# A change to a kernel

A Trainium2 kernel in raw Bass. Each change is traced through the code before it is run; then its result is given, and at the end why.

## The inputs

From the reference program:

~~~python
kernel_name = 'mk_decoder_postln_d1_seqx_r2_754a04'
~~~

The reference program's inputs, by name, type and shape:

~~~text
x: float32 [4, 2048, 512]
ctx_1024: float32 [4, 154, 512]
fside_1x16xSxS2_0: float32 [1, 16, 2048, 154]
L0_attn_Wq: float32 [512, 512]
L0_attn_Wk: float32 [512, 512]
L0_attn_fc1_w: float32 [16, 1]
L0_attn_fc1_b: float32 [16]
L0_attn_fc2_w: float32 [512, 16]
L0_attn_fc2_b: float32 [512]
L0_xattn_w_out: float32 [512, 512]
L0_ffn_W_in: float32 [512, 2048]
L0_ffn_b_in: float32 [2048]
L0_ffn_W_out: float32 [2048, 512]
L0_ffn_b_out: float32 [512]
~~~

## The kernel

This version passes the check below. Parts that the changes do not touch are left out, as marked.

~~~python
import numpy as np
import concourse.bass as bass
from concourse import mybir
from collections import namedtuple
from contextlib import ExitStack
F32 = mybir.dt.float32
F16 = mybir.dt.float16
BF16 = mybir.dt.bfloat16
ALU = mybir.AluOpType
ACT = mybir.ActivationFunctionType
AX = mybir.AxisListType
RMAX = bass.bass_isa.ReduceOp.max
P = 128
BATCH, SEQ, DIM = 4, 2048, 512
KEYS = 154
HEADS = 16
HD = DIM // HEADS
INNER = 16
FF = 2048
KC = DIM // P
BLK = 512
EPS = 1e-5
FC2_ROWS = 6 * (INNER + 1)
# ... lines 24 to 30 stand in the diff
def self_attention_stage(nc, x_rows, x_cols, wq_cols, wk_cols, fc1_w, fc1_b, fc2_stack, fc2_select,
                         rope_cos, rope_sin, causal_bias, identity, key_stack, key_blocks, ks_dram, kb_dram, x1_rows, bias_rows, b_rows, rows_in,
                         block, sems):
    BLOCKS = SEQ // BLK
    SCORE_SCALE = float(DIM) ** -0.5
# ... lines 36 to 38 left out
    OVERFLOW = float(np.finfo(np.float32).max) * YSCALE ** 2
    JOBS = 2 * KC
    BF16_MAX = (2.0 - 2.0 ** -7) * 2.0 ** 127
    with ExitStack() as ctx:
        def sb(name, shape, dt):
            return ctx.enter_context(nc.sbuf_tensor(name, shape, dt))
        def sem(name):
            return sems.enter_context(nc.semaphore(name))
        w_hi = sb("w_hi", [P, 2, KC, DIM], F16)
        w_lo = sb("w_lo", [P, 2, KC, DIM], F16)
        cos_sb = sb("cos_sb", [P, 2, SEQ], BF16)
        sin_sb = sb("sin_sb", [P, 2, SEQ], BF16)
        xc = sb("xc", [P, 2, KC, BLK], F32)
        x_hi = sb("x_hi", [P, 2, KC, BLK], F16)
        x_lo = sb("x_lo", [P, 2, KC, BLK], F16)
        raw = sb("raw", [P, 2, KC, BLK], BF16)
        rope_t = sb("rope_t", [P, 4, 2, BLK], BF16)
# ... lines 56 to 67 left out
        qT = sb("qT", [P, 2, KC, BLK], BF16)
        exp_out = sb("exp_out", [P, 2, 1024], BF16)
        part = sb("part", [P, 2, 4, 2], F32)
# ... lines 71 to 73 left out
        hT = sb("hT", [FC2_ROWS, BLK], BF16)
# ... lines 75 to 88 left out
        ps_proj = [ctx.enter_context(nc.psum_tensor(f"ps_proj{i}", [P, BLK], F32)) for i in range(2)]
        ps_s = [ctx.enter_context(nc.psum_tensor(f"ps_s{i}", [P, 1024], F32)) for i in range(2)]
        ps_h = ctx.enter_context(nc.psum_tensor("ps_h", [P, 512], F32))
# ... lines 92 to 114 left out
        exp_done = sem("exp_done")
# ... lines 116 to 138 left out
        def at(b, j, off):
            return b + (j + off) // BLOCKS, (j + off) % BLOCKS
        def inside(b, j):
            return not isinstance(b, int) or 0 <= b * BLOCKS + j < NBLOCKS
# ... lines 143 to 156 left out
        def _(sp):
            sp.dma_start(w_stage[:, 0], wk_cols.rearrange("(c p) o -> p c o", p=P)).then_inc(weights_in[0], 16)
            sp.dma_start(xc[:, 0], x_cols[0, :, 0:BLK].rearrange("(c p) t -> p c t", p=P)).then_inc(xc_in[0], 16)
            sp.dma_start(w_stage[:, 1], wq_cols.rearrange("(c p) o -> p c o", p=P)).then_inc(weights_in[1], 16)
            sp.dma_start(xc[:, 1], x_cols[0, :, BLK:2 * BLK].rearrange("(c p) t -> p c t", p=P)).then_inc(xc_in[1], 16)
# ... lines 162 to 175 left out
        def _(pool):
# ... lines 177 to 184 left out
            pool.dma_start(fc1_wb[:, 0:INNER], fc1_w.rearrange("d a -> a d").to_broadcast([P, INNER])).then_inc(consts_in, 16)
            pool.dma_start(fc1_bb[:, 0:INNER], fc1_b.rearrange("(a d) -> a d", a=1).to_broadcast([P, INNER])).then_inc(consts_in, 16)
# ... lines 187 to 202 left out
            def split_keys(b, j):
# ... lines 204 to 214 left out
                pool.tensor_tensor(ks16[HD:2 * HD, :], ks_stage[HD:2 * HD, :], ks16[HD:2 * HD, :],
                                   ALU.subtract).then_inc(key_low, 1)
# ... lines 217 to 232 left out
        def _(act):
# ... lines 234 to 242 left out
            def exps(b, j, lo, hi):
                if not inside(b, j):
                    return
                for s in [s for s, piece in enumerate(PIECES) if piece[0] // 4 == j][lo:hi]:
# ... lines 247 to 250 left out
                    if counts(b * NPIECE + s - 1):
                        act.wait_ge(exp_done, b * NPIECE + s - 1)
                    act.activation(exp_out[:, s % 2, 0:w], ps_s[s % 2][:, 0:w], ACT.Exp, scale=SCORE_SCALE,
                                   accum_out=part[:, j % 2, i % 4, k0 // 1024:k0 // 1024 + 1]).then_inc(exp_done, 1)
            def attn_relu(b, j):
# ... lines 256 to 261 left out
                act.activation(hT[:, :], ps_h16[0:FC2_ROWS, 0:BLK], ACT.Copy).then_inc(hT_ready, 1)
# ... lines 263 to 273 left out
            def scale_rows(b, j):
# ... lines 275 to 280 left out
                act.activation(xs[:], xr[:, j % 2], ACT.Copy, scale=YSCALE).then_inc(xs_ready, 1)
# ... lines 282 to 298 left out
        def _(dve):
            dve.memset(fc1_wb[:], 0.0).then_inc(consts_set, 1)
            dve.memset(fc1_bb[:], 1.0).then_inc(consts_set, 1)
            def split_weights(m):
                dve.wait_ge(weights_in[m], 16)
                dve.tensor_scalar(w_hi[:, m], w_stage[:, m], WSCALE, None, ALU.mult).then_inc(w_hi_ready, 1)
                dve.wait_ge(w_hi_ready, m + 1)
                dve.scalar_tensor_tensor(out=w_lo[:, m].rearrange("p c o -> p (c o)"),
                                         in0=w_stage[:, m].rearrange("p c o -> p (c o)"), scalar=WSCALE,
                                         in1=w_hi[:, m].rearrange("p c o -> p (c o)"),
                                         op0=ALU.mult, op1=ALU.subtract).then_inc(w_lo_ready, 1)
            def split(b, j):
# ... lines 311 to 318 left out
                dve.tensor_tensor(x_lo[:, j % 2], xc[:, j % 2], x_hi[:, j % 2], ALU.subtract).then_inc(x_lo_ready, 1)
            def rope_parts(b, j, m):
# ... lines 321 to 330 left out
                for q, (a, t) in enumerate(((x_1, cos_b), (x_2, sin_b), (x_2, cos_b), (x_1, sin_b))):
                    dve.tensor_tensor(rope_t[:, q], a, t, ALU.mult).then_inc(rope_products, 1)
            def rope_sums(b, j, m):
# ... lines 334 to 346 left out
                dve.tensor_tensor(dst[:, 0:2, :], rope_t[:, 0], rope_t[:, 1], ALU.subtract).then_inc(rope_half, 1)
# ... lines 348 to 350 left out
            def first_layer(b, j):
# ... lines 352 to 354 left out
                dve.wait_ge(exp_done, b * NPIECE + done_after[j])
                if counts(n):
                    dve.wait_ge(pre_step, 9 * n)
                if j < 2:
                    dve.tensor_copy(o_sum[:], part[:, j % 2, :, 0]).then_inc(o_ready, 1)
                else:
                    dve.tensor_tensor(o_sum[:], part[:, j % 2, :, 0], part[:, j % 2, :, 1], ALU.add).then_inc(o_ready, 1)
                dve.wait_ge(o_ready, n + 1)
                for t in range(4):
                    dve.scalar_tensor_tensor(out=pre[:, t, :], in0=fc1_wb[:], scalar=o_sum[:, t:t + 1],
                                             in1=fc1_bb[:], op0=ALU.mult, op1=ALU.add).then_inc(pre_step, 1)
# ... lines 366 to 371 left out
                dve.tensor_copy(h_parts[:, :, 0:3 * R].rearrange("p t (a r) -> p t a r", r=R),
                                pre[:, :, None, :].to_broadcast([P, 4, 3, R])).then_inc(pre_step, 1)
                dve.wait_ge(pre_step, 9 * n + 6)
                dve.tensor_tensor(pre[:], pre[:], h_parts[:, :, 0:R], ALU.subtract).then_inc(pre_step, 1)
                dve.wait_ge(pre_step, 9 * n + 7)
                dve.tensor_copy(h_parts[:, :, 3 * R:5 * R].rearrange("p t (a r) -> p t a r", r=R),
                                pre[:, :, None, :].to_broadcast([P, 4, 2, R])).then_inc(pre_step, 1)
                dve.wait_ge(pre_step, 9 * n + 8)
                dve.tensor_tensor(h_parts[:, :, 5 * R:6 * R], pre[:], h_parts[:, :, 3 * R:4 * R],
                                  ALU.subtract).then_inc(pre_step, 1)
            def residual(b, j):
# ... lines 383 to 388 left out
                for t in range(4):
# ... lines 390 to 394 left out
                    dve.tensor_scalar(stats[:, 1, t:t + 1], stats[:, 0, t:t + 1], -1.0 / DIM, None,
                                      ALU.mult).then_inc(mean_ready, 1)
# ... lines 397 to 402 left out
            def variance(b, j):
# ... lines 404 to 409 left out
                dve.tensor_scalar(finite[:], stats[:, 2, :], OVERFLOW, 1.0 / YSCALE, ALU.is_le,
                                  ALU.mult).then_inc(finite_ready, 1)
                dve.tensor_scalar(var[:], stats[:, 2, :], OVERFLOW, 1.0 / (DIM * YSCALE ** 2), ALU.min,
                                  ALU.mult).then_inc(ssq_capped, 1)
                dve.wait_ge(ssq_capped, n + 1)
                dve.tensor_scalar(var[:], var[:], EPS, None, ALU.add).then_inc(var_ready, 1)
            def normalise(b, j):
                if not inside(b, j):
                    return
                n = b * BLOCKS + j
                dve.wait_ge(rstd_ready, n + 1)
                dve.wait_ge(finite_ready, n + 1)
                dve.tensor_tensor(stats[:, 3, :], stats[:, 3, :], finite[:], ALU.mult).then_inc(scale_ready, 1)
                dve.wait_ge(scale_ready, n + 1)
                if counts(16 * (b * 2 + j // 2)):
                    dve.wait_ge(x1_out[j % 2], 16 * (b * 2 + j // 2))
                for t in range(4):
                    dve.tensor_scalar(x1[:, j % 2, t, :], y[:, j % 2, t, :], stats[:, 3, t:t + 1],
                                      None, ALU.mult).then_inc(x1_ready, 1)
# ... lines 429 to 433 left out
            def split_second_layer():
                dve.tensor_scalar(fc2_f[:], fc2_f[:], YSCALE, None, ALU.mult).then_inc(operands_ready, 1)
# ... lines 436 to 438 left out
                dve.tensor_scalar(fc2_sum[:], fc2_part[:], fc2_pick[:, 0:1], None, ALU.mult).then_inc(operands_ready, 1)
                dve.tensor_tensor(fc2_f[:], fc2_f[:], fc2_part[:], ALU.subtract).then_inc(operands_ready, 1)
# ... lines 441 to 443 left out
                dve.scalar_tensor_tensor(out=fc2_sum[:], in0=fc2_part[:], scalar=fc2_pick[:, 1:2], in1=fc2_sum[:],
                                         op0=ALU.mult, op1=ALU.add).then_inc(operands_ready, 1)
                dve.tensor_tensor(fc2_f[:], fc2_f[:], fc2_part[:], ALU.subtract).then_inc(operands_ready, 1)
                dve.wait_ge(operands_ready, 8)
                dve.scalar_tensor_tensor(out=fc2_sb[:], in0=fc2_f[:], scalar=fc2_pick[:, 2:3], in1=fc2_sum[:],
                                         op0=ALU.mult, op1=ALU.add).then_inc(operands_ready, 1)
# ... lines 450 to 464 left out
        def _(pe):
            def project(b, j, m, o):
# ... lines 467 to 477 left out
                for s, (w, x_, c) in enumerate(terms):
                    mm = pe.matmul(ps_proj[job % 2][:], w[:, m, c, o * P:(o + 1) * P], x_[:, j % 2, c, :],
                                   start=(s == 0), stop=(s == len(terms) - 1))
                mm.then_inc(proj_done, 1)
            def scores(b, j, lo, hi):
# ... lines 483 to 486 left out
                for s, (i, k0, w) in [(s, piece) for s, piece in enumerate(PIECES) if piece[0] // 4 == j][lo:hi]:
                    if counts(b * NPIECE + s - 1):
                        pe.wait_ge(exp_done, b * NPIECE + s - 1)
                    for h in range(0, w, BLK):
                        wh = min(BLK, w - h)
                        out = ps_s[s % 2][:, h:h + wh]
                        for c in range(KC):
# ... lines 494 to 496 left out
                            mm = pe.matmul(out, qT[:, j % 2, c, (i % 4) * P:(i % 4 + 1) * P],
                                           kT[:, c, k0 + h:k0 + h + wh], start=(c == 0), stop=(c == KC - 1))
                    mm.then_inc(scores_ready, 1)
            def transpose_pre(b, j):
# ... lines 501 to 506 left out
                for t in range(4):
                    mm = pe.transpose(ps_h16[0:FC2_ROWS, t * P:(t + 1) * P], h_parts[:, t, :], ident_bf[:])
                mm.then_inc(pre_T, 1)
# ... lines 510 to 535 left out
    return SelfAttentionDone(x1_out=x1_out, ks_out=ks_out, kb_out=kb_out, proj_done=proj_done, raw_ready=raw_ready,
                             rope_ready=rope_ready, exp_done=exp_done, hT_ready=hT_ready, y_ready=y_ready,
                             scores_ready=scores_ready, a_ready=a_ready, blocks=NBLOCKS, jobs=NBLOCKS * JOBS,
                             pieces=BATCH * NPIECE)
def cross_attention_stage(nc, x1_rows, ks_dram, kb_dram, v_main, v_tail, bias_rows, bias_main, bias_tail,
                          w_out, identity, x2_rows, amax_x, b_rows, rows_in, block, done):
    UNITS = BATCH * SEQ // BLK
    BLOCKS = SEQ // BLK
    SCALE = float(HD) ** -0.5
    WSCALE = 64.0
    with ExitStack() as ctx:
        def sb(name, shape, dt):
            return ctx.enter_context(nc.sbuf_tensor(name, shape, dt))
        def sem(name):
            return ctx.enter_context(nc.semaphore(name))
# ... lines 551 to 553 left out
        ident_h = sb("ident_h", [P, P], F16)
        kb = sb("kb", [P, 2, HEADS * KEYS], F16)
        ks = sb("ks", [STACK, 2, HEADS, KPAD], F16)
        x1t = sb("x1t", [P, 2, DIM], F32)
        stack = sb("stack", [P, 2, HEADS, P], F16)
        q16 = sb("q16", [P, 2, DIM], F16)
        q_heads = sb("q_heads", [P, 2, DIM], F16)
        qs = sb("qs", [P, 2, HEADS, BLK], F16)
# ... lines 562 to 577 stand in the diff
        bn = sb("bn", [P, 2, 6], F32)
        bn_spacer = sb("bn_spacer", [P, 1], F32)
        mv = sb("mv", [P, 2, 2], F32)
        vare = sb("vare", [P, 2], F32)
        rstd = sb("rstd", [P, 2], F32)
        x2t = sb("x2t", [P, 2, DIM], F32)
        amax_t = sb("amax_t", [P, 2], F32)
        amax_run = sb("amax_run", [P, 1], F32)
        spacer = sb("spacer", [P, 1], F32)
        ps_m = [ctx.enter_context(nc.psum_tensor(f"ps_m{i}", [P, 512], F32)) for i in range(2)]
# ... lines 588 to 595 stand in the diff
        wo_in = sem("wo_in")
        half_set = sem("half_set")
        ident_ready = sem("ident_ready")
        x1_in = pair("x1_in")
# ... lines 600 to 602 left out
        v_in = pair("v_in")
        bt_in = [sem(f"bt_in{g}") for g in range(GROUPS)]
        q16_ready = sem("q16_ready")
        high_ready = sem("q_high_ready")
        low_ready = sem("q_low_ready")
        qT_in = pair("qT_in")
        mx_done = sem("mx_done")
        mx_ready = sem("mx_ready")
        st_in = pair("st_in")
# ... lines 612 to 625 stand in the diff
        mv_ready = sem("mv_ready")
        vare_ready = sem("vare_ready")
        rstd_ready = sem("rstd_ready2")
        x2_ready = sem("x2_ready")
# ... lines 630 to 632 left out
        def at(n, i, off):
            return n + (i + off) // 4, (i + off) % 4
        def inside(n, i):
            return not isinstance(n, int) or 0 <= 4 * n + i < QUARTERS
# ... lines 637 to 645 left out
        def over_spans(eng, quarter):
            for q in range(-8, 16):
                quarter(q // 16, q // 4 % 4, q % 4)
            for s in range(1, UNITS // BATCH - 1):
                for b in range(BATCH):
# ... lines 651 to 657 left out
        def first(n):
            return isinstance(n, int) and n == 0
# ... lines 660 to 662 left out
        def _(sp):
# ... lines 664 to 709 left out
            def load_ks(b, e):
                rows = ks_dram[b].rearrange("r (h k) -> r h k", h=HEADS)
                sp.dma_start(ks[0:3 * HD, e], rows[0:3 * HD]).then_inc(ks_in[e], 16)
                sp.dma_start(ks[3 * HD:STACK, e], rows[3 * HD:STACK]).then_inc(ks_in[e], 16)
            def load_v(b, e):
                sp.dma_start(vm[:, e], v_main[b]).then_inc(v_in[e], 16)
                sp.dma_start(vt[:, e], v_tail[b]).then_inc(v_in[e], 16)
# ... lines 717 to 725 left out
            def quarter(s, b, i):
# ... lines 727 to 752 left out
                if isinstance(s, int) and n >= UNITS:
                    return
                if i == 0 and not (isinstance(s, int) and n >= UNITS - 2):
                    sp.wait_ge(mx_done, 32 * (n + 1))
# ... lines 757 to 763 stand in the diff
                    sp.wait_ge(biased, 5 * (4 * n + i))
                    load_bias(s + 1, i - 1)
                if not first(n) and b == 0 and i == 0:
                    sp.wait_ge(biased, 20 * n)
                    load_bias(s, GROUPS - 1)
            for q in range(-8, QUARTERS + 9):
                quarter(q // 16, q // 4 % 4, q % 4)
# ... lines 771 to 776 stand in the diff
            def low_half(s, b, t):
                if not inside(4 * s + b, t):
                    return
                tile = 4 * (4 * s + b) + t
                pool.wait_ge(q16_ready, tile + 1)
                if not (isinstance(tile, int) and tile < 2):
                    pool.wait_ge(st_in[t % 2], 16 * (2 * (4 * s + b) + t // 2))
                pool.tensor_tensor(stack[:, t % 2, :, 2 * HD:3 * HD],
# ... lines 785 to 797 stand in the diff
                tile = 4 * (4 * s + b) + t
                pool.wait_ge(vare_ready, tile + 1)
                pool.tensor_tensor(rstd[:, t % 2:t % 2 + 1], vare[:, t % 2:t % 2 + 1], minus_half[:],
                                   ALU.pow).then_inc(rstd_ready, 1)
            def finish(s, b, t):
# ... lines 803 to 810 left out
                pool.tensor_tensor(spacer[:], minus_half[:], minus_half[:], ALU.mult)
                pool.tensor_scalar(x2t[:, e], y[:, e], mv[:, e, 0:1], rstd[:, e:e + 1],
                                   ALU.subtract, ALU.mult).then_inc(x2_ready, 1)
# ... lines 814 to 817 left out
            def quarter(s, b, i):
# ... lines 819 to 823 left out
                if isinstance(s, int) and not 0 <= n < 4 * (UNITS // BATCH - 1):
# ... lines 825 to 835 left out
        def _(act):
            def token_half(nu, t):
# ... lines 838 to 844 left out
                act.activation(q16[:, t % 2], x1t[:, t % 2], ACT.Copy).then_inc(q16_ready, 1)
            def stack_halves(nu, t):
# ... lines 847 to 851 left out
                x = x1t[:, t % 2].rearrange("p (h d) -> p h d", d=HD)
                act.activation(stack[:, t % 2, :, 0:HD], x, ACT.Copy)
                act.activation(stack[:, t % 2, :, HD:2 * HD], x, ACT.Copy).then_inc(high_ready, 1)
            def weights(n, g, k):
                if not inside(n, g):
                    return
# ... lines 858 to 887 stand in the diff
                token_half(*at(n, i, 7))
            over_quarters(act, quarter)
        @block.vector
        def _(dve):
            def maximum(nu, t, k):
# ... lines 893 to 898 left out
                dve.tensor_reduce(stack[:, t % 2, 2 * k:2 * k + 2, 3 * HD], ps_m[k % 2][:, 0:2 * KEYS].rearrange(
                    "p (h k) -> p h k", h=2), AX.X, ALU.max, negate=True).then_inc(mx_ready, 1)
            def add_bias(n, g, k):
# ... lines 902 to 905 left out
                if first(n) and g == 0 and k == 0:
# ... lines 907 to 909 left out
                    dve.wait_ge(done.kb_out, 16 * done.blocks)
                if k == 0:
                    dve.wait_ge(bt_in[g], 32 * (n // 4 + 1))
                if not (isinstance(at, int) and at < 4):
# ... lines 914 to 934 stand in the diff
                tile = 4 * nu + t
                s = t % 2
                dve.wait_ge(w_done, tile + 1)
                dve.wait_ge(xres_in[s], 16 * (2 * nu + t // 2 + 1))
                if not (isinstance(tile, int) and tile < 2):
                    dve.wait_ge(x2_ready, tile - 1)
                dve.scalar_tensor_tensor(out=y[:, s], in0=ps_w[:], scalar=1.0 / WSCALE, in1=xres[:, s],
                                         op0=ALU.mult, op1=ALU.add).then_inc(y_ready, 1)
# ... lines 943 to 952 left out
            dve.tensor_copy(ident_h[:], ident_f[:]).then_inc(ident_ready, 1)
# ... lines 954 to 970 left out
            def split_w_out():
                dve.wait_ge(wo_in, 32)
                for half, stage in enumerate((y, x2t)):
                    dve.tensor_scalar(wo_hi[:, 2 * half:2 * half + 2], stage[:], WSCALE, None,
                                      ALU.mult).then_inc(wo_ready, 1)
                for half, stage in enumerate((y, x2t)):
                    dve.wait_ge(wo_ready, half + 1)
                    dve.scalar_tensor_tensor(out=wo_lo[:, 2 * half:2 * half + 2].rearrange("p c n -> p (c n)"),
                                             in0=stage[:].rearrange("p c n -> p (c n)"), scalar=WSCALE,
                                             in1=wo_hi[:, 2 * half:2 * half + 2].rearrange("p c n -> p (c n)"),
                                             op0=ALU.mult, op1=ALU.subtract).then_inc(wo_ready, 1)
                dve.wait_ge(wo_ready, 4)
            dve.memset(amax_run[:], 0.0).then_inc(amax_set, 1)
            def quarter(n, i, e):
                if first(n) and i == 3:
                    split_w_out()
                for k in range(8):
# ... lines 988 to 999 stand in the diff
                        running_max(*at(n, i, -8))
            over_quarters(dve, quarter)
        @block.tensor
        def _(pe):
            def max_pair(nu, t, eu, k):
# ... lines 1005 to 1007 left out
                if k == 0:
                    pe.wait_ge(qT_in[t % 2], 16 * (2 * nu + t // 2 + 1))
                    pe.wait_ge(kb_in[eu], 16 * (nu // 2 + 1))
# ... lines 1011 to 1014 left out
                pe.matmul(out, q_heads[:, t % 2, (k // 2) * P:(k // 2 + 1) * P],
                          kb[:, eu, 2 * k * KEYS:(2 * k + 2) * KEYS], start=True, stop=False)
                pe.matmul(out, ident_h[:], b_rows[:, t, 2 * k:2 * k + 2, :],
                          start=False, stop=True).then_inc(mx_done, 1)
            def logits(n, e, g, k):
# ... lines 1020 to 1022 left out
                if first(n) and g == 0 and k == 0:
                    pe.wait_ge(done.exp_done, done.pieces)
# ... lines 1025 to 1033 left out
                if k == 0:
                    for j in range(4):
                        mm = pe.matmul(out[KTAIL * j:KTAIL * (j + 1), :], ks[:, e, 4 * g + j, P:KPAD],
                                       qs[0:STACK, e, 4 * g + j, :], start=True, stop=True)
                else:
# ... lines 1039 to 1083 stand in the diff
                        pe.wait_ge(y_ready, tile)
                for a, w in ((0, wo_hi), (1, wo_hi), (0, wo_lo)):
                    mm = pe.matmul(ps_w[:], combT[:, eu, a, c, t * P:(t + 1) * P], w[:, c, :],
                                   start=(c == 0 and a == 0 and w is wo_hi), stop=(c == KC - 1 and w is wo_lo))
                if c == KC - 1:
                    mm.then_inc(w_done, 1)
# ... lines 1090 to 1092 left out
            def quarter(n, i, e):
                group = (*at(n, i, -1), (e + (i - 1) // 4) % 2)
                tile = (*at(n, i, -6), (e + (i - 6) // 4) % 2)
                for k in range(8):
# ... lines 1097 to 1106 stand in the diff
def feed_forward_stage(nc, x2_rows, amax_x, w_in_rows, b_in, w_out_rows, b_out, identity, hidden, resid, out):
    NBLK = BATCH * SEQ // BLK
    FC = FF // P
    FG = FC // 4
# ... lines 1111 to 1114 left out
    with ExitStack() as outer:
        def keep(name, shape, dt):
            return outer.enter_context(nc.sbuf_tensor(name, shape, dt))
        w2 = keep("w2", [P, FC, DIM], F16)
# ... lines 1119 to 1122 left out
        hT = keep("hT4", [P, FG, 4, BLK], F32)
        hT_in = [outer.enter_context(nc.semaphore(f"hT_in{g}")) for g in range(FG)]
        with ExitStack() as ctx:
            def sb(name, shape, dt):
                return ctx.enter_context(nc.sbuf_tensor(name, shape, dt))
            def sem(name):
                return ctx.enter_context(nc.semaphore(name))
# ... lines 1130 to 1132 left out
            ident_h = sb("ident_h3", [P, P], F16)
            b_in_sb = sb("b_in_sb", [P, FC], F32)
            w_stage = sb("w_stage3", [P, FG, 4, DIM], F32)
            w_int = sb("w_int", [P, 2, 4, DIM], F16)
# ... lines 1137 to 1144 left out
            w1 = sb("w1", [P, KC, FF], F16)
# ... lines 1146 to 1149 left out
            x_hi = sb("x_hi3", [P, 2, 4, DIM], F16)
            x_lo = sb("x_lo3", [P, 2, 4, DIM], F16)
            xT = sb("xT", [P, 2, 2, 4, KC, P], F16)
            h = sb("h", [P, FG, 4, BLK], F32)
            amax_t = sb("amax_t3", [P, 1], F32)
            amax_run = sb("amax_run3", [P, 1], F32)
            ps_t = [ctx.enter_context(nc.psum_tensor(f"ps_t3{i}", [P, 512], F32)) for i in range(2)]
            ps_h = [ctx.enter_context(nc.psum_tensor(f"ps_h3{i}", [P, BLK], F32)) for i in range(4)]
# ... lines 1158 to 1187 left out
            def _(sp):
                def turn(n, e):
                    if not (isinstance(n, int) and n < 2):
                        sp.wait_ge(h_done, 16 * (n - 1))
                    for a, (half, ready) in enumerate(((x_hi, x_hi_ready), (x_lo, x_lo_ready))):
                        sp.wait_ge(ready, n + 1)
                        sp.dma_start_transpose(xT[:, e, a].rearrange("p t c r -> p (t c) r"),
                                               half[:, e].rearrange("p t d -> p (t d)")).then_inc(xT_in[e], 16)
# ... lines 1196 to 1198 left out
                sp.dma_start(b_out_sb[:], b_out.rearrange("(a d) -> a d", a=1).to_broadcast([P, DIM])).then_inc(b_out_in, 16)
# ... lines 1200 to 1223 left out
            def _(pool):
                pool.wait_ge(ax_in, 16)
                pool.partition_all_reduce(ax_all[:], ax[:], P, RMAX).then_inc(reduced, 1)
                for g in range(FG):
                    s = g % FG
                    pool.wait_ge(w_scaled, g + 1)
                    for c in range(4):
                        pool.tensor_scalar(w_stage[:, s, c, :], w_stage[:, s, c, :], w_scale[:, s, c:c + 1], ROUND,
                                           ALU.mult, ALU.add).then_inc(w_shifted, 1)
# ... lines 1233 to 1265 left out
            def _(act):
                def copy_weights(g, c):
                    k = 4 * g + c
                    act.wait_ge(wT_done, k + 1)
                    act.activation(w1[:, :, k * P:(k + 1) * P],
                                   ps_t[k % 2][:, :].bitcast(F16)[:, 0:KC * P].rearrange("p (c t) -> p c t", t=P),
                                   ACT.Copy).then_inc(wT_ready, 1)
# ... lines 1273 to 1298 left out
            def _(dve):
                dve.memset(amax_run[:], 0.0).then_inc(h_run, 1)
                dve.wait_ge(consts_in, 32)
                dve.tensor_copy(ident_h[:], ident_f[:]).then_inc(ident_ready, 1)
                def weight_scales(g):
# ... lines 1304 to 1310 left out
                    dve.reciprocal(w_scale[:, s], am).then_inc(amax_ready, 1)
                    dve.wait_ge(amax_ready, 3 * g + 3)
                    dve.tensor_scalar(w_scale[:, s], w_scale[:, s], W_MAX, None, ALU.mult).then_inc(w_scaled, 1)
                def round_w_in(g):
# ... lines 1315 to 1317 left out
                    dve.tensor_scalar(w_int[:, g % 2], w_stage[:, g], ROUND, None, ALU.subtract).then_inc(w_int_ready, 1)
                def quantise_w_out(i):
# ... lines 1320 to 1323 left out
                    for c in range(4):
                        dve.tensor_scalar(w_stage[:, s, c, :], w_stage[:, s, c, :], w_scale[:, s, c:c + 1], ROUND,
                                          ALU.mult, ALU.add).then_inc(w2_shifted, 1)
                    dve.wait_ge(w2_shifted, 4 * i + 4)
                    dve.tensor_scalar(w2[:, 4 * i:4 * i + 4, :], w_stage[:, s], ROUND, None,
                                      ALU.subtract).then_inc(w_int_ready, 1)
                def split(n, e):
# ... lines 1331 to 1334 left out
                    dve.tensor_scalar(x_int[:], xb[:, e], x_scale[:], ROUND, ALU.mult, ALU.add).then_inc(x_shifted, 1)
# ... lines 1336 to 1341 left out
                    dve.tensor_scalar(x_hi[:, e], x_int[:], ROUND, None, ALU.subtract).then_inc(x_hi_ready, 1)
                    dve.wait_ge(x_hi_ready, n + 1)
                    dve.scalar_tensor_tensor(out=x_lo[:, e].rearrange("p t d -> p (t d)"),
                                             in0=x_int[:].rearrange("p t d -> p (t d)"), scalar=ROUND,
                                             in1=x_hi[:, e].rearrange("p t d -> p (t d)"),
                                             op0=ALU.subtract, op1=ALU.subtract).then_inc(x_lo_ready, 1)
# ... lines 1348 to 1355 left out
                def x_scales():
# ... lines 1357 to 1359 left out
                    dve.reciprocal(x_scale[:], ax_all[:]).then_inc(scale_step, 1)
                    dve.wait_ge(scale_step, 2)
                    dve.tensor_scalar(x_scale[:], x_scale[:], A_MAX, None, ALU.mult).then_inc(scale_step, 1)
                    dve.wait_ge(scale_step, 3)
                def unit_scales(g):
                    dve.wait_ge(amax_ready, 3 * g + 2)
                    dve.tensor_scalar(col_scale[:, 4 * g:4 * g + 4], amax1[:, 4 * g:4 * g + 4], ax_all[:],
                                      1.0 / (A_MAX * W_MAX), ALU.mult, ALU.mult).then_inc(scale_step, 1)
# ... lines 1368 to 1398 left out
                dve.reciprocal(w2_rec[:], w2_max[:]).then_inc(w2_step, 1)
                dve.wait_ge(w2_step, 2)
                dve.tensor_scalar(row_scale[:], amax2[:], w2_rec[:], None, ALU.mult).then_inc(w2_step, 1)
            @block.tensor
            def _(pe):
                def transpose_weights(k):
# ... lines 1405 to 1410 left out
                    for c in range(KC):
                        mm = pe.transpose(ps_t[k % 2][:, :].bitcast(F16)[:, c * P:(c + 1) * P],
                                          w_int[:, (k // 4) % 2, k % 4, c * P:(c + 1) * P], ident_h[:])
                    mm.then_inc(wT_done, 1)
# ... lines 1415 to 1418 left out
                def blk(n, e):
# ... lines 1420 to 1423 left out
                    for f in range(FC):
# ... lines 1425 to 1430 left out
                        for a in range(2):
                            for c in range(KC):
                                mm = pe.matmul(ps_h[f % 4][:], w1[:, c, f * P:(f + 1) * P], xT[:, e, a, :, c, :],
                                               start=(a == 0 and c == 0), stop=(a == 1 and c == KC - 1))
                        mm.then_inc(h_done, 1)
# ... lines 1436 to 1445 left out
        with ExitStack() as ctx:
            def sb(name, shape, dt):
                return ctx.enter_context(nc.sbuf_tensor(name, shape, dt))
            def sem(name):
                return ctx.enter_context(nc.semaphore(name))
# ... lines 1451 to 1467 left out
            ps = [ctx.enter_context(nc.psum_tensor(f"ps4{i}", [P, DIM], F32)) for i in range(4)]
# ... lines 1469 to 1528 left out
            def _(act):
# ... lines 1530 to 1536 left out
                def high(n, e, g):
# ... lines 1538 to 1541 left out
                    act.activation(g_hi[:, e, 4 * g:4 * g + 4, :], g32[:, g], ACT.Copy).then_inc(hi_ready, 1)
# ... lines 1543 to 1560 left out
            def _(dve):
# ... lines 1562 to 1564 left out
                dve.reciprocal(h_scale[:], amax_h[:]).then_inc(scale_step, 1)
                dve.wait_ge(scale_step, 2)
                dve.tensor_scalar(h_scale[:], h_scale[:], A_MAX, None, ALU.mult).then_inc(scale_step, 1)
                dve.tensor_scalar(o_scale[:], amax_h[:], 1.0 / A_MAX, None, ALU.mult).then_inc(scale_step, 1)
                dve.wait_ge(scale_step, 4)
                dve.tensor_scalar(w2_max[:], w2_max[:], 1.0 / W_MAX, None, ALU.mult).then_inc(scale_step, 1)
                dve.wait_ge(scale_step, 5)
                dve.tensor_tensor(o_scale[:], o_scale[:], w2_max[:], ALU.mult).then_inc(scale_step, 1)
# ... lines 1573 to 1580 left out
                def low(n, e, g):
# ... lines 1582 to 1585 left out
                    dve.tensor_tensor(g_lo[:, e, 4 * g:4 * g + 4, :], g32[:, g], g_hi[:, e, 4 * g:4 * g + 4, :],
                                      ALU.subtract).then_inc(lo_ready, 1)
                def residual(n, t):
# ... lines 1589 to 1594 left out
                    dve.scalar_tensor_tensor(out=y[:, s], in0=ps[t][:], scalar=o_scale[:], in1=xrb[:, s],
                                             op0=ALU.mult, op1=ALU.add).then_inc(y_ready, 1)
# ... lines 1597 to 1603 left out
                def finish(n, t):
# ... lines 1605 to 1609 left out
                    dve.tensor_scalar(o[:, s], y[:, s], mv[:, s, 0:1], rstd[:, s:s + 1],
                                      ALU.subtract, ALU.mult).then_inc(out_ready, 1)
# ... lines 1612 to 1632 left out
            def _(pe):
                def blk(n, e):
                    for t in range(4):
                        if not (isinstance(n, int) and n == 0):
                            pe.wait_ge(y_ready, 4 * n + t - 3)
                        for f in range(FC):
                            if t == 0 and f % 4 == 0:
                                pe.wait_ge(lo_ready, 4 * n + f // 4 + 1)
                            for a, g in enumerate((g_hi, g_lo)):
                                mm = pe.matmul(ps[t][:], g[:, e, f, t * P:(t + 1) * P], w2[:, f, :],
                                               start=(f == 0 and a == 0), stop=(f == FC - 1 and a == 1))
                        mm.then_inc(o_done, 1)
# ... lines 1645 to 1651 left out
def build(nc, x_rows, x_cols, wq_cols, wk_cols, fc1_w, fc1_b, fc2_stack, fc2_select, rope_cos, rope_sin, causal_bias,
          identity, key_stack, key_blocks, v_main, v_tail, bias_rows, bias_main, bias_tail, w_out,
          w_in_rows, b_in, w_out_rows, b_out, out):
    x1_rows = nc.dram_tensor("x1_rows", (BATCH, SEQ, DIM), F32).ap()
    x2_rows = nc.dram_tensor("x2_rows", (BATCH, SEQ, DIM), F32).ap()
    ks_dram = nc.dram_tensor("ks_dram", (BATCH, STACK, HEADS * KPAD), F16).ap()
    kb_dram = nc.dram_tensor("kb_dram", (BATCH, P, HEADS * KEYS), F16).ap()
    amax_x = nc.dram_tensor("amax_x", (P, 1), F32).ap()
    hidden = nc.dram_tensor("hidden", (BATCH * SEQ // BLK, 4, P, 4, BLK), F32).ap()
    resid = nc.dram_tensor("resid", (BATCH * SEQ // BLK, P, 4, DIM), F32).ap()
    with nc.Block() as block, ExitStack() as sems:
        rows_in = [sems.enter_context(nc.semaphore(f"rows_in{t}")) for t in range(4)]
        b_rows = sems.enter_context(nc.sbuf_tensor("b_rows", [P, 4, HEADS, KEYS], F16, side="right"))
# ... lines 1665 to 1667 left out
        cross_attention_stage(nc, x1_rows, ks_dram, kb_dram, v_main, v_tail, bias_rows, bias_main, bias_tail, w_out,
                              identity, x2_rows, amax_x, b_rows, rows_in, block, done)
    feed_forward_stage(nc, x2_rows, amax_x, w_in_rows, b_in, w_out_rows, b_out, identity, hidden, resid, out)
def rope_tables():
    inv_freq = np.float32(32.0) ** (-np.arange(0, DIM, 2, dtype=np.float32) / np.float32(DIM))
    angle = inv_freq[:, None] * np.arange(SEQ, dtype=np.float32)[None, :]
    return np.cos(angle).astype(np.dtype("bfloat16")), np.sin(angle).astype(np.dtype("bfloat16"))
def host_arrays(**inputs):
    arr = {k: np.asarray(v) for k, v in inputs.items()}
    cos, sin = rope_tables()
    q, k = np.meshgrid(np.arange(P), np.arange(P), indexing="ij")
    bias = arr["fside_1x16xSxS2_0"][0]
    ctxk = arr["ctx_1024"].reshape(BATCH, KEYS, HEADS, HD)
    by_dim = ctxk.transpose(0, 3, 2, 1)
    key_stack = np.zeros((BATCH, STACK, HEADS, KPAD), np.float32)
    for r in range(3):
# ... lines 1684 to 1704 stand in the diff
        w_out=arr["L0_xattn_w_out"],
        w_in_rows=arr["L0_ffn_W_in"].T,
        b_in=arr["L0_ffn_b_in"].reshape(FF // P, P).T,
        w_out_rows=arr["L0_ffn_W_out"],
# ... lines 1709 to 1715 left out
        fc2_stack=np.tile(np.concatenate([arr["L0_attn_fc2_w"].T, arr["L0_attn_fc2_b"][None]]), (6, 1)),
        fc2_select=np.repeat(np.eye(3, dtype=np.float32)[[0, 1, 2, 0, 1, 0]], INNER + 1, axis=0),
        rope_cos=cos,
        rope_sin=sin,
        causal_bias=np.where(k > q, np.float32(-1e30), np.float32(0.0)).astype(np.dtype("bfloat16")),
        identity=np.eye(P, dtype=np.float32),
    )
    return {name: np.ascontiguousarray(a) for name, a in out.items()}
ARGUMENTS = ["x_rows", "x_cols", "wq_cols", "wk_cols", "fc1_w", "fc1_b", "fc2_stack", "fc2_select", "rope_cos", "rope_sin",
             "causal_bias", "identity", "key_stack", "key_blocks", "v_main", "v_tail", "bias_rows", "bias_main",
             "bias_tail", "w_out", "w_in_rows", "b_in", "w_out_rows", "b_out"]
def kernel(**inputs):
# ... lines 1728 to 1733 left out
    out = nc.dram_tensor("out", (BATCH, SEQ, DIM), F32, kind="ExternalOutput").ap()
# ... lines 1735 to 1737 left out
~~~

## The check

Each version is built for the chip and then run in the instruction-level simulator with its race detector on. The run must end, and the outputs must be finite and agree with the reference within bounds. A version can fail by a data race, a semaphore race, a deadlock, NaN or inf, wrong values, a read of memory that it has not written, or a refusal by the build. The simulator fills memory that was never written with NaN and refuses most reads of bytes that still belong to an earlier tile. The race detector takes semaphore waits and drains, with what follows from them, as order. Queue order serves between TensorE's matmuls and transposes, except in the row-tile case below; on another engine it does not order a compute instruction's write after an earlier compute instruction's read, whatever the distance. It also counts as data races, when nothing orders them, two engines on one PSUM bank and 32-partition quadrant, reads included; two matmuls from different row tiles of one tiling mode into one bank and quadrant; and two Pool instructions in which different Q7 cores both read or both write the same 16 partitions, the cores being counted from each operand's start partition. A wait on an engine's compute instruction covers its earlier compute instructions. Most reads of SBUF or PSUM bytes last written under another tensor's name are refused, padding included.

## Change 1, to the kernel above

~~~diff
--- before.py
+++ after.py
@@ -24,7 +24,6 @@
 KPAD = 160
 KTAIL = 32
 GROUPS = HEADS // 4
-VW = HD + 1
 STACK = 3 * HD + 1
 SelfAttentionDone = namedtuple("SelfAttentionDone", "x1_out ks_out kb_out proj_done raw_ready rope_ready exp_done "
                                "hT_ready y_ready scores_ready a_ready blocks jobs pieces")
@@ -562,16 +561,16 @@
         wo_hi = sb("wo_hi", [P, KC, DIM], F16)
         wo_lo = sb("wo_lo", [P, KC, DIM], F16)
         minus_half = sb("minus_half2", [P, 1], F32)
-        vm = sb("vm", [P, 2, HEADS, VW], F32)
-        vt = sb("vt", [P, 2, GROUPS, 4 * VW], F32)
+        vm = sb("vm", [P, 2, HEADS, HD], F32)
+        vt = sb("vt", [P, 2, GROUPS, P], F32)
+        one_main = sb("one_main", [P, HD], F32)
+        one_tail = sb("one_tail", [P, P], F32)
         bt_main = sb("bt_main", [P, GROUPS, 4, BLK], F32)
         bt_tail = sb("bt_tail", [P, GROUPS, BLK], F32)
         logit = sb("logit", [P, 4, BLK], F32)
         pT = sb("pT", [P, 2, 5, BLK], F32)
-        rsum = sb("rsum", [P, 2, 2, 4], F32)
-        comb = sb("comb", [P, 2, 2, P], F32)
-        comb_hi = sb("comb_hi", [P, 2, 2, P], F16)
-        comb_lo = sb("comb_lo", [P, 2, 2, P], F16)
+        rsum = sb("rsum", [P, BLK], F32)
+        comb = sb("comb", [P, BLK], F32)
         combT = sb("combT", [P, 2, 2, KC, BLK], F16)
         xres = sb("xres", [P, 2, DIM], F32)
         y = sb("y2", [P, 2, DIM], F32)
@@ -588,8 +587,7 @@
         ps_l = [ctx.enter_context(nc.psum_tensor(f"ps_l{i}", [P, 512], F32)) for i in range(2)]
         ps_o = [ctx.enter_context(nc.psum_tensor(f"ps_o{i}", [P, 512], F32)) for i in range(2)]
         ps_w = ctx.enter_context(nc.psum_tensor("ps_w", [P, 512], F32))
-        ps_t = ctx.enter_context(nc.psum_tensor("ps_t", [P, 512], F32))
-        ps_t16 = ps_t[:, :].bitcast(F16)
+        ps_s = ctx.enter_context(nc.psum_tensor("ps_s2", [P, 512], F32))
         x2_out = pair("x2_out")
         amax_out = sem("amax_out")
         consts_in = sem("consts_in2")
@@ -612,14 +610,14 @@
         lg_done = sem("lg_done")
         biased = sem("biased")
         exp_done = sem("exp_done2")
+        ones_ready = sem("ones_ready")
+        sums_done = sem("sums_done")
         pv_done = sem("pv_done")
         rsum_ready = sem("rsum_ready")
         comb_ready = sem("comb_ready")
         comb_high = sem("comb_high")
         comb_split = sem("comb_split")
         wo_ready = sem("wo_ready")
-        ct_done = sem("ct_done")
-        ct_ready = sem("ct_ready")
         w_done = sem("w_done")
         y_ready = sem("y_ready2")
         bn_ready = sem("bn_ready")
@@ -757,7 +755,7 @@
                     load_kb((b + 2) % BATCH, b % 2)
                 if i == 1 and not last(n):
                     if not first(n):
-                        sp.wait_ge(pv_done, 8 * n)
+                        sp.wait_ge(pv_done, 4 * n)
                     load_ks((b + 1) % BATCH, (b + 1) % 2)
                     load_v((b + 1) % BATCH, (b + 1) % 2)
                 if not (isinstance(s, int) and s == UNITS // BATCH - 1) and b == BATCH - 1 and i >= 1:
@@ -771,6 +769,12 @@
         @block.gpsimd
         def _(pool):
             pool.memset(minus_half[:], -0.5).then_inc(half_set, 1)
+            pool.memset(one_main[:], 1.0).then_inc(ones_ready, 1)
+            pool.memset(one_tail[:], 0.0).then_inc(ones_ready, 1)
+            pool.wait_ge(ones_ready, 2)
+            for j in range(4):
+                pool.memset(one_tail[KTAIL * j:KTAIL * (j + 1), HD * j:HD * (j + 1)], 1.0).then_inc(ones_ready, 1)
+                pool.wait_ge(ones_ready, 3 + j)
             def load_rows(s, t):
                 pool.dma_start(b_rows[:, t], bias_rows.rearrange("h (s t p) k -> t p h s k", t=4, p=P)[
                     t, :, :, bass.ds(s, 1), :].rearrange("p h s k -> p h (s k)")).then_inc(rows_in[t], 16)
@@ -785,13 +789,12 @@
                                    x1t[:, t % 2].rearrange("p (h d) -> p h d", d=HD),
                                    q16[:, t % 2].rearrange("p (h d) -> p h d", d=HD), ALU.subtract).then_inc(low_ready, 1)
             def combined_low(s, b, g):
-                if not inside(4 * s + b, g):
-                    return
-                group = 4 * (4 * s + b) + g
-                pool.wait_ge(comb_high, group + 1)
-                if not (isinstance(group, int) and group == 0):
-                    pool.wait_ge(ct_done, group)
-                pool.tensor_tensor(comb_lo[:], comb[:], comb_hi[:], ALU.subtract).then_inc(comb_split, 1)
+                n = 4 * s + b
+                if not inside(n, g):
+                    return
+                pool.wait_ge(comb_high, 4 * n + g + 1)
+                pool.tensor_tensor(combT[:, n % 2, 1, g, :], comb[:], combT[:, n % 2, 0, g, :],
+                                   ALU.subtract).then_inc(comb_split, 1)
             def reciprocal_root(s, b, t):
                 if not inside(4 * s + b, t):
                     return
@@ -858,30 +861,20 @@
                 group = 4 * n + g
                 act.wait_ge(biased, 5 * group + k + 1)
                 if k == 0 and not (isinstance(group, int) and group < 2):
-                    act.wait_ge(pv_done, 2 * (group - 1))
+                    act.wait_ge(pv_done, group - 1)
                 act.activation(pT[:, g % 2, k, :], logit[:, (g + k) % 4], ACT.Exp, scale=SCALE).then_inc(exp_done, 1)
             def combined_high(nu, g):
                 if not inside(nu, g):
                     return
-                group = 4 * nu + g
-                act.wait_ge(comb_ready, 2 * group + 2)
-                if not (isinstance(group, int) and group == 0):
-                    act.wait_ge(ct_done, group)
-                act.activation(comb_hi[:], comb[:], ACT.Copy).then_inc(comb_high, 1)
-            def copy_combined(nu, g, eu):
-                if not inside(nu, g):
-                    return
-                act.wait_ge(ct_done, 4 * nu + g + 1)
-                if not (isinstance(nu, int) and nu < 2):
+                act.wait_ge(comb_ready, 4 * nu + g + 1)
+                if nu >= 2:
                     act.wait_ge(w_done, 4 * (nu - 1))
-                act.activation(combT[:, eu, :, g, :], ps_t16.rearrange("p (a t) -> p a t", a=2),
-                               ACT.Copy).then_inc(ct_ready, 1)
+                act.activation(combT[:, nu % 2, 0, g, :], comb[:], ACT.Copy).then_inc(comb_high, 1)
             def quarter(n, i, e):
-                copy_combined(*at(n, i, -3), (e + (i - 3) // 4) % 2)
                 weights(n, i, 0)
+                combined_high(*at(n, i, -2))
                 weights(n, i, 1)
                 weights(n, i, 2)
-                combined_high(*at(n, i, -2))
                 weights(n, i, 3)
                 stack_halves(*at(n, i, 6))
                 weights(n, i, 4)
@@ -914,21 +907,23 @@
                     dve.wait_ge(exp_done, at - 3)
                 bias = bt_tail[:, g] if k == 0 else bt_main[:, g, k - 1]
                 dve.tensor_tensor(logit[:, (g + k) % 4], ps_l[(5 * g + k) % 2][:], bias, ALU.add).then_inc(biased, 1)
-            def normalise(nu, g, c):
+            def reciprocal_sums(nu, g):
                 if not inside(nu, g):
                     return
-                at = 2 * (4 * nu + g) + c
-                o = ps_o[c][:, 0:8 * VW].rearrange("p (a w) -> p a w", w=VW)
-                dve.wait_ge(pv_done, at + 1)
-                if not (isinstance(at, int) and at < 2):
-                    dve.wait_ge(comb_ready, at - 1)
-                dve.reciprocal(rsum[:, c].rearrange("p t h -> p (t h)"), o[:, :, HD]).then_inc(rsum_ready, 1)
-                dve.wait_ge(rsum_ready, at + 1)
-                if not (isinstance(at, int) and at < 2):
-                    dve.wait_ge(comb_split, 4 * nu + g)
-                dve.tensor_tensor(comb[:, c].rearrange("p t (h d) -> p (t h) d", d=HD), o[:, :, 0:HD],
-                                  rsum[:, c].rearrange("p t h -> p (t h)")[:, :, None].to_broadcast([P, 8, HD]),
-                                  ALU.mult).then_inc(comb_ready, 1)
+                group = 4 * nu + g
+                dve.wait_ge(sums_done, group + 1)
+                if group >= 1:
+                    dve.wait_ge(comb_ready, group)
+                dve.reciprocal(rsum[:], ps_s[:]).then_inc(rsum_ready, 1)
+            def normalise(nu, g):
+                if not inside(nu, g):
+                    return
+                group = 4 * nu + g
+                dve.wait_ge(pv_done, group + 1)
+                dve.wait_ge(rsum_ready, group + 1)
+                if group >= 1:
+                    dve.wait_ge(comb_split, group)
+                dve.tensor_tensor(comb[:], ps_o[group % 2][:], rsum[:], ALU.mult).then_inc(comb_ready, 1)
             def residual(nu, t):
                 if not inside(nu, t):
                     return
@@ -988,12 +983,12 @@
                     maximum(*at(n, i, 5), k)
                     if k < 5:
                         add_bias(n, i, k)
-                    if k == 1:
-                        normalise(*at(n, i, -2), 1)
                     if k == 7:
                         residual(*at(n, i, -6))
-                    if k == 5:
-                        normalise(*at(n, i, -1), 0)
+                    if k == 4:
+                        reciprocal_sums(*at(n, i, -1))
+                    if k == 6:
+                        normalise(*at(n, i, -1))
                     if k == 6:
                         magnitude(*at(n, i, -8))
                     if k == 7:
@@ -1039,45 +1034,40 @@
                     mm = pe.matmul(out[:, :], ks[:, e, 4 * g + k - 1, 0:P], qs[0:STACK, e, 4 * g + k - 1, :],
                                    start=True, stop=True)
                 mm.then_inc(lg_done, 1)
-            def values(nu, g, eu, t, part):
+            def sums(nu, g):
                 if not inside(nu, g):
                     return
-                c = t // 2
-                at = 2 * (4 * nu + g) + c
-                if part == 0 and t % 2 == 0:
-                    pe.wait_ge(exp_done, 5 * (4 * nu + g + 1))
-                    pe.wait_ge(v_in[eu], 32 * (nu // 2 + 1))
-                    if not (isinstance(at, int) and at < 2):
-                        pe.wait_ge(comb_ready, at - 1)
-                base = (t % 2) * 4 * VW
-                tok = slice(t * P, (t + 1) * P)
-                if part == 0:
-                    pe.matmul(ps_o[c][:, base:base + 4 * VW], pT[:, g % 2, 0, tok], vt[:, eu, g, :],
-                              start=(t % 2 == 0), stop=False, skip_group_check=True)
+                group = 4 * nu + g
+                pe.wait_ge(exp_done, 5 * group + 1)
+                if group == 0:
+                    pe.wait_ge(ones_ready, 6)
                 else:
-                    h = part - 1
-                    mm = pe.matmul(ps_o[c][:, base + h * VW:base + (h + 1) * VW], pT[:, g % 2, part, tok],
-                                   vm[:, eu, 4 * g + h, :], start=False, stop=(part == 4 and t % 2 == 1),
-                                   skip_group_check=True)
-                    if part == 4 and t % 2 == 1:
-                        mm.then_inc(pv_done, 1)
-            def transpose_combined(nu, g):
+                    pe.wait_ge(rsum_ready, group)
+                pe.matmul(ps_s[:], one_tail[:], pT[:, g % 2, 0, :], start=True, stop=False, skip_group_check=True)
+                pe.wait_ge(exp_done, 5 * (group + 1))
+                for h in range(4):
+                    mm = pe.matmul(ps_s[HD * h:HD * (h + 1), :], one_main[:], pT[:, g % 2, 1 + h, :],
+                                   start=False, stop=True, skip_group_check=True)
+                mm.then_inc(sums_done, 1)
+            def values(nu, g, eu):
                 if not inside(nu, g):
                     return
-                pe.wait_ge(comb_split, 4 * nu + g + 1)
-                if not first(4 * nu + g):
-                    pe.wait_ge(ct_ready, 4 * nu + g)
-                for a, half in enumerate((comb_hi, comb_lo)):
-                    for t in range(4):
-                        mm = pe.transpose(ps_t16[:, (4 * a + t) * P:(4 * a + t + 1) * P], half[:, t // 2, t % 2, :],
-                                          ident_h[:])
-                mm.then_inc(ct_done, 1)
+                group = 4 * nu + g
+                pe.wait_ge(v_in[eu], 32 * (nu // 2 + 1))
+                if group >= 2:
+                    pe.wait_ge(comb_ready, group - 1)
+                out = ps_o[group % 2]
+                pe.matmul(out[:], vt[:, eu, g, :], pT[:, g % 2, 0, :], start=True, stop=False, skip_group_check=True)
+                for h in range(4):
+                    mm = pe.matmul(out[HD * h:HD * (h + 1), :], vm[:, eu, 4 * g + h, :], pT[:, g % 2, 1 + h, :],
+                                   start=False, stop=True, skip_group_check=True)
+                mm.then_inc(pv_done, 1)
             def project(nu, t, eu, c):
                 if not inside(nu, t):
                     return
                 tile = 4 * nu + t
                 if c == 0:
-                    pe.wait_ge(ct_ready, 4 * (nu + 1))
+                    pe.wait_ge(comb_split, 4 * (nu + 1))
                     if first(tile):
                         pe.wait_ge(wo_ready, 4)
                     if not first(tile):
@@ -1097,10 +1087,10 @@
                     max_pair(*at(n, i, 5), (e + (i + 5) // 4) % 2, k)
                     if k < 5:
                         logits(n, e, i, k)
-                    for v in range(20 * k // 8, 20 * (k + 1) // 8):
-                        values(*group, v // 5, v % 5)
-                    if k == 0:
-                        transpose_combined(*at(n, i, -3))
+                    if k == 2:
+                        sums(*at(n, i, -1))
+                    if k == 4:
+                        values(*group)
                     if k in PROJECT_AT:
                         project(*tile, PROJECT_AT.index(k))
             over_quarters(pe, quarter)
@@ -1684,21 +1674,19 @@
         key_stack[:, r * HD:(r + 1) * HD, :, :KEYS] = by_dim
     key_stack[:, 3 * HD, :, :KEYS] = 1.0
     key_blocks = np.zeros((BATCH, 4, HD, GROUPS, 4, KEYS), np.float32)
-    v_main = np.ones((BATCH, P, HEADS, VW), np.float32)
-    v_main[:, :, :, :HD] = ctxk[:, :P]
-    v_tail = np.zeros((BATCH, 4, KTAIL, GROUPS, 4, VW), np.float32)
+    v_main = ctxk[:, :P]
+    v_tail = np.zeros((BATCH, 4, KTAIL, GROUPS, 4, HD), np.float32)
     bias_tail = np.full((GROUPS, 4, KTAIL, SEQ), -1e30, np.float32)
     tail = KEYS - P
     for j in range(4):
         key_blocks[:, j, :, :, j, :] = by_dim[:, :, j::4, :]
-        v_tail[:, j, :tail, :, j, :HD] = ctxk[:, P:, j::4, :]
-        v_tail[:, j, :tail, :, j, HD] = 1.0
+        v_tail[:, j, :tail, :, j, :] = ctxk[:, P:, j::4, :]
         bias_tail[:, j, :tail, :] = bias[j::4, :, P:].transpose(0, 2, 1)
     out = dict(
         key_stack=key_stack.reshape(BATCH, STACK, HEADS * KPAD),
         key_blocks=key_blocks.reshape(BATCH, P, HEADS * KEYS),
         v_main=v_main,
-        v_tail=v_tail.reshape(BATCH, P, GROUPS, 4 * VW),
+        v_tail=v_tail.reshape(BATCH, P, GROUPS, P),
         bias_rows=bias,
         bias_main=bias[:, :, :P].transpose(0, 2, 1),
         bias_tail=bias_tail.reshape(GROUPS, P, SEQ),
~~~

### Trace

1. Hunks in order.
- `VW` removed.
- SBUF: `vm` [P,2,16,32], `vt` [P,2,4,128], new `one_main`, `one_tail`; `rsum`, `comb` become [P,512] F32; `comb_hi`, `comb_lo` removed.
- PSUM: `ps_t` replaced by `ps_s`.
- Semaphores: `ones_ready`, `sums_done` added; `ct_done`, `ct_ready` removed.
- SP: `pv_done` wait 8n becomes 4n.
- Pool: six memsets; `combined_low` writes `combT[:, n%2, 1, g]`.
- ACT: `pv_done` wait rescaled; `combined_high` writes `combT[:, nu%2, 0, g]`; `copy_combined` removed.
- DVE: `reciprocal_sums` at k=4, `normalise` at k=6, both offset -1.
- PE: `sums` at k=2, `values` at k=4; `transpose_combined` removed; `project` waits on `comb_split`.
- Host: ones column dropped from `v_main`, `v_tail`.

2. Shapes and build. `matmul(ps_s[:], one_tail[:], pT[:, g%2, 0, :])` has K=128, M=128, N=512: one bank. The head matmuls have M=32 and write partitions 0, 32, 64, 96, column tiles whose position the output's start partition gives. All operands are F32. PSUM holds 2+2+2+1+1 = 8 banks. SBUF per partition: `vm` 4224 to 4096, `vt` 2112·2 = 4224 to 4096, ones +640, `rsum` 64 to 2048, `comb` 2048 unchanged, `comb_hi` and `comb_lo` -1024: net +1344 bytes; the total cannot be formed. `v_main` is (4,128,16,32) and `v_tail` reshapes 4·32 by 4 by 4·32, matching `vm[:, e]`, `vt[:, e]`. The new tests `nu >= 2`, `group >= 1`, `n % 2` need integers; the printed SP and `over_spans` loops are Python ranges, and the body of `over_quarters` is left out.

3. Pool memsets. Can two memsets of `one_tail` race across Q7 cores? `one_main` and `one_tail` full memsets touch different tensors. `pool.wait_ge(ones_ready, 2)` needs both; each block memset is followed by a wait for 3, 4, 5, 6. All increments come from Pool, so each value has one meaning. PE's `wait_ge(ones_ready, 6)` at group 0 covers every write.

4. Written-bits of `ps_s` and `ps_o`. The first matmul has `start=True` and M=128: the Trainium skill's page "PSUM — Partial Sum Buffer" states that this clears the bits of the bank on the quadrants written and sets them on its columns, here all 512. The four head matmuls with `start=False` then add in their own quadrant. All use rows 0 to 127, so no second row tile is involved.

5. Values. `ps_s[32j+m, t]` = sum of tail rows 32j..32j+31 of `pT[:, ., 0]` plus the 128 main rows of head j. Padding rows 26 to 31 now count with weight 1; `bias_tail` is -1e30 there, so Exp gives 0. `vt` is block diagonal, so `ps_o[32j+d, t]` is head 4g+j, dim d: channel 128g+32j+d, the layout `project` reads as `combT[:, eu, a, c]`. Is `nu % 2` equal to `eu`? The SP loads use `(b+1) % 2` and n = 4s+b, so unit parity is the slot.

6. `pT` ordering. Group 0: `sums` waits `exp_done` 1, then 5; `values(0)` follows on PE, behind that wait. Group 7 waits 36 and 40; group 63 waits 316 and 320. ACT overwrites slot g%2 at group 2 after `pv_done` 1. That increment sits on the last matmul of `values(0)`, issued after `sums(0)`, and matmuls complete in program order. Both readers are covered.

7. `ps_s`, `rsum`, `ps_o`, `comb`. `reciprocal_sums(G)` waits `sums_done` G+1; `sums(G+1)` waits `rsum_ready` G+1 before overwriting. `rsum` is rewritten after `comb_ready` G, the `normalise(G-1)` read. `normalise(G)` waits `pv_done` G+1, `rsum_ready` G+1, and `comb_split` G. Does that cover ACT's read of `comb`? `combined_low(G-1)` waits `comb_high` G first, so it does. `values(G)` reuses `ps_o[G%2]` after `comb_ready` G-1, the read of group G-2: for G=2 the value 1. One PSUM input per DVE instruction.

8. `combT` reuse; the removed waits were `ct_done` and `ct_ready`. Unit 2, g=0: ACT waits `w_done` 4, all tiles of unit 0 projected. Pool's write of the low half waits `comb_high` 9, which follows that wait. Unit 15 waits 56. `project` waits `comb_split` 4(nu+1); each increment follows its `comb_high`, so both halves are written. The low half is a Pool subtract of F32 and F16 into F16, SBUF only, all 128 partitions.

9. SP: `values` now increments once per group, so 4n means units below n are done, as 8n did; slot (b+1)%2 was read by unit n-1. `ks` readers (`logits`) precede those matmuls on PE.

10. Is there a cycle? Take quarter Q. PE order: `logits(Q,0..2)`, `sums(Q-1)` at k=2, `logits(Q,3)`, `logits(Q,4)`, `values(Q-1)`. `sums(Q-1)` needs ACT's `weights(Q-1,4)`, which needs only quarter Q-1 work, and `rsum_ready` Q-1 from DVE's quarter Q-1. DVE at k=4 waits on `sums(Q-1)`, at k=6 on `values(Q-1)`. `values(Q-1)` needs `normalise(Q-3)`, from quarter Q-2. PE's `max_pair` up to k=4 waits on DVE maxima of earlier k, all before DVE's k=6 point. ACT's `weights(Q,0)` needs `pv_done` Q-1, `values(Q-2)` of quarter Q-1. `combined_high(Q-2)` needs `normalise(Q-2)`, DVE quarter Q-1, k=6; its `w_done` for group 8 (ACT quarter 10) needs tile 3, projected in PE quarter 9.

11. The Pool link. `normalise(G)` in DVE quarter G+1, k=6, needs `combined_low(G-1)`, which needs `combined_high(G-1)` in ACT quarter G+1 after `weights(G+1,0)`. In the old code `normalise(nu,g,0)` stood in the same quarter at k=5 with the same `comb_split` wait, and `combined_high` stood later on ACT; the producer moved earlier, the consumer later. Anything Pool runs ahead of `combined_low(G-1)` therefore needed DVE only before k=5. Pool's quarter order is left out.

12. The `project` link. Tile 4nu is projected in PE quarter 4nu+6 and needs `combined_low(4nu+3)`, fed by ACT quarter 4nu+5. Before, `transpose_combined` waited the same `comb_split` count at k=0 of that quarter, so the wait is no earlier. Pool work queued before `combined_low` may wait on `stack_halves`, `token_half` or `st_in`; ACT reaches these through `weights(Q,1..4)`, fed by `logits` and `add_bias` at k≤4. One new edge: `logits(Q,3)` now sits behind `sums(Q-1)`, whose waits all lie in quarter Q-1. No cycle forms.

13. First write of `ps_s2` after stage one. The banks are inherited from the self-attention stage. `sums(0)` runs in quarter 1 behind `logits(0,0,0)`, which waits `done.exp_done` and further left-out lines. `one_main`, `one_tail` memsets run at the head of Pool's section, on SBUF bytes that stage one used; PE, ACT or DVE of stage one may still be touching them. The neighbour `minus_half` memset shows no printed wait, but it is 4 bytes, while the new ones are 640 bytes, and the offsets of later buffers shift. Both stages share one `block` with no printed barrier. Pool's last stage-one waits and the allocator's placement are left out, so this stays open.

14. Weighing. Counts, slots, bits and values close in steps 3 to 12, and no fault is certain. The possible one is step 13: early Pool memsets onto bytes under stage-one tensors, with no printed wait on `done`. The printed lines cannot show the overlap. Among the printed accesses the riskiest is Pool's write to `combT[:, n%2, 1, g]`, closed by `pool.wait_ge(comb_high, 4*n+g+1)` behind ACT's `w_done` wait. The forecast is a pass, with a data race as the main alternative.

Verdict before the run: it passes the check (chance of passing: 57 in 100).

### Result

The version passed the check. It also gave the right result on a Trainium2 chip.

## Why change 1 passed

A near version failed with a data race:

~~~text
RaceCondition: Serialization hazard (Pool instruction with Q7 core 0 writing SBUF partitions 32-47 then Pool instruction with Q7 core 2 writing SBUF partitions 32-47): the earlier instruction is Pool instruction #183 and engine Pool is only synchronized with Pool instructions through #181 when the current instruction issues; two Q7 cores both reading, or both writing, the same 16 SBUF partitions at the same time can corrupt data and hang the Pool engine (seen on trn2 hardware). Make the Pool engine wait for the earlier instruction's completion before it issues the current one.
Earlier instruction:
[cut]
~~~

From that version to this one:

~~~diff
--- before.py
+++ after.py
@@ -775,4 +775,5 @@
             for j in range(4):
                 pool.memset(one_tail[KTAIL * j:KTAIL * (j + 1), HD * j:HD * (j + 1)], 1.0).then_inc(ones_ready, 1)
+                pool.wait_ge(ones_ready, 3 + j)
             def load_rows(s, t):
                 pool.dma_start(b_rows[:, t], bias_rows.rearrange("h (s t p) k -> t p h s k", t=4, p=P)[
~~~

The weakest place was the four block memsets `pool.memset(one_tail[KTAIL * j:KTAIL * (j + 1), ...], 1.0)`. Their partition ranges, 0-31, 32-63, 64-95 and 96-127, are disjoint, but that does not make them safe.

The deciding rule is stated by the check and by the message: two Q7 cores must not both write the same 16 partitions in unordered Pool instructions. Cores are counted from the operand's start partition. The j=1 memset starts at 32, so core 0 writes partitions 32-47. An instruction starting at partition 0 over all 128 partitions gives those partitions to core 2.

The near version lacked `pool.wait_ge(ones_ready, 3 + j)`. The earlier instruction, #183, is likely the j=1 memset, with Pool synchronised only through #181, likely the full `one_tail` memset. The later one is likely the first full-width Pool compute instruction after the loop; the message is cut and does not name it.

The Trainium skill's page "GPSIMD Engine Reference" states that consecutive Pool instructions are no barrier between cores. Here the waits for 3, 4, 5 and 6 finish each memset before Pool issues anything more, and the last of them shields all later Pool work. The hazard is real on trn2; no run of the near version on a chip is shown. This version gave the right result on a chip.

The trace in hindsight. Step 3 decided it: it quoted the waits for 3, 4, 5, 6, but tested memsets only against each other, not against later Pool work.

False: step 2's SBUF count. `comb_hi` and `comb_lo` were 1024 bytes each per partition, so removing them frees 2048 bytes, not 1024, and the net change is +320 bytes, not +1344. The verdict does not depend on it.

Step 14 named the `combT` write as riskiest and missed the core hazard. Steps 2, 11 and 13 rested on left-out lines. The pass settles them: space fits, no cycle forms through Pool's order, and the early memsets raised no race with stage one.

To carry over. When a change adds Pool instructions whose operand starts at a non-zero partition, count the Q7 cores from that start partition. Then check that a completion wait or an explicit drain stands before any later Pool instruction in which a different core also reads, or also writes, the same 16 partitions.
